# A change to a kernel

A Trainium2 kernel in Tile for eight cores. Each change is traced through the code before it is run; then its result is given, and at the end why.

## The reference

~~~python
import numpy as np
import jax
import jax.numpy as jnp
def _softmax(x, axis=-1):
    return jax.nn.softmax(x, axis=axis)
def _gelu(x):
    return jax.nn.gelu(x, approximate=True)
def _silu(x):
    return jax.nn.silu(x)
def _sigmoid(x):
    return jax.nn.sigmoid(x)
def _layernorm(x, axis=-1, eps=1e-05):
    m = jnp.mean(x, axis=axis, keepdims=True)
    v = jnp.var(x, axis=axis, keepdims=True)
    return (x - m) / jnp.sqrt(v + eps)
def _scatter_add(tgt, idx, src, axis=0):
    return tgt.at[idx].add(src)
def _segment_sum(src, seg, n):
    return jax.ops.segment_sum(src, seg, n)
kernel_name = 'mk_seq_preln_d1_jaxref_r8_d7b363'
def setup_float32(seed: int=0):
    np.random.seed(seed)
    _w = jnp.asarray
    def _L0_attn_setup():
        import jax, jax.numpy as jnp
        import numpy as np
        NUM_HEADS = 16
        DIM = 128
        key = jax.random.key(0)
        kx, kwq, kbq, kwk, kbk = jax.random.split(key, 5)
        B, N, C = (2, 256, DIM)
        s = 1.0 / np.sqrt(C)
        return {'x': jax.random.normal(kx, (B, N, C), dtype=jnp.float32), 'Wq': jax.random.normal(kwq, (C, C), dtype=jnp.float32) * s, 'bq': jax.random.normal(kbq, (C,), dtype=jnp.float32) * 0.01, 'Wk': jax.random.normal(kwk, (C, C), dtype=jnp.float32) * s, 'bk': jax.random.normal(kbk, (C,), dtype=jnp.float32) * 0.01}
    _L0_attn_in = _L0_attn_setup()
    def _L0_ffn_setup():
        import jax, jax.numpy as jnp
        import numpy as np
        D_MODEL = 128
        N_EXPERTS = 8
        TOP_K = 2
        FFN_HIDDEN = 4 * D_MODEL
        key = jax.random.key(0)
        ks = jax.random.split(key, 6)
        def xavier(k, shape):
            fan_in, fan_out = (shape[-2], shape[-1])
            lim = jnp.sqrt(6.0 / (fan_in + fan_out))
            return jax.random.uniform(k, shape, jnp.float32, -lim, lim)
        x = jax.random.normal(ks[0], (4, 256, D_MODEL), jnp.float32)
        w_gate = xavier(ks[1], (N_EXPERTS, D_MODEL))
        W1 = xavier(ks[2], (N_EXPERTS, D_MODEL, FFN_HIDDEN))
        b1 = jnp.zeros((N_EXPERTS, FFN_HIDDEN), jnp.float32)
        W2 = xavier(ks[3], (N_EXPERTS, FFN_HIDDEN, D_MODEL))
        b2 = jnp.zeros((N_EXPERTS, D_MODEL), jnp.float32)
        return {'x': x, 'w_gate': w_gate, 'W1': W1, 'b1': b1, 'W2': W2, 'b2': b2}
    _L0_ffn_in = _L0_ffn_setup()
    _d = {'L0_attn_x': _L0_attn_in['x'], 'L0_attn_Wq': _L0_attn_in['Wq'], 'L0_attn_bq': _L0_attn_in['bq'], 'L0_attn_Wk': _L0_attn_in['Wk'], 'L0_attn_bk': _L0_attn_in['bk'], 'L0_ffn_w_gate': _L0_ffn_in['w_gate'], 'L0_ffn_W1': _L0_ffn_in['W1'], 'L0_ffn_b1': _L0_ffn_in['b1'], 'L0_ffn_W2': _L0_ffn_in['W2'], 'L0_ffn_b2': _L0_ffn_in['b2']}
    _x0 = _d['L0_attn_x']
    _d['L0_attn_x'] = jax.random.normal(jax.random.fold_in(jax.random.key(0), 1), (4, 512, 128), dtype=_x0.dtype)
    del _x0
    return _d
def reference_float32(L0_attn_x, L0_attn_Wq, L0_attn_bq, L0_attn_Wk, L0_attn_bk, L0_ffn_w_gate, L0_ffn_W1, L0_ffn_b1, L0_ffn_W2, L0_ffn_b2):
    def _L0_attn_ref(x, Wq, bq, Wk, bk):
        import jax, jax.numpy as jnp
        import numpy as np
        NUM_HEADS = 16
        DIM = 128
        B, N, C = x.shape
        H = NUM_HEADS
        Dh = C // H
        q = (x @ Wq + bq).reshape(B, N, H, Dh).transpose(0, 2, 1, 3)
        k = (x @ Wk + bk).reshape(B, N, H, Dh).transpose(0, 2, 1, 3)
        v = k
        scale = C ** (-0.5)
        attn = jnp.einsum('bhnd,bhmd->bhnm', q, k) * scale
        attn = jax.nn.softmax(attn, axis=-1)
        out = jnp.einsum('bhnm,bhmd->bhnd', attn, v)
        return out.transpose(0, 2, 1, 3).reshape(B, N, C)
    def _L0_ffn_ref(x, w_gate, W1, b1, W2, b2):
        import jax, jax.numpy as jnp
        import numpy as np
        D_MODEL = 128
        N_EXPERTS = 8
        TOP_K = 2
        FFN_HIDDEN = 4 * D_MODEL
        B, S, D = x.shape
        flat_x = x.reshape(-1, D)
        gate = jax.nn.softmax(flat_x @ w_gate.T, axis=-1)
        topk_scores, topk_idx = jax.lax.top_k(gate, TOP_K)
        cw = (jax.nn.one_hot(topk_idx, N_EXPERTS, dtype=flat_x.dtype) * topk_scores[..., None]).sum(axis=1)
        h = jax.nn.gelu(jnp.einsum('td,edh->teh', flat_x, W1) + b1, approximate=False)
        y = jnp.einsum('teh,ehd->ted', h, W2) + b2
        out = jnp.einsum('ted,te->td', y, cw)
        return out.reshape(B, S, D)
    x = L0_attn_x
    x = x + _L0_attn_ref(_layernorm(x, axis=-1), L0_attn_Wq, L0_attn_bq, L0_attn_Wk, L0_attn_bk)
    x = x + _L0_ffn_ref(_layernorm(x, axis=-1), L0_ffn_w_gate, L0_ffn_W1, L0_ffn_b1, L0_ffn_W2, L0_ffn_b2)
    return x
_drawn_inputs = setup_float32
def setup_float32(seed=0):
    import zlib
    import numpy as np
    out = dict(_drawn_inputs(seed))
    spreads = {'L0_ffn_b1': (0.0, 0.1), 'L0_ffn_b2': (0.0, 0.1)}
    factors = {'L0_attn_bq': 37.686, 'L0_attn_bk': 3.684}
    for name, (base, spread) in spreads.items():
        noise = np.random.default_rng([zlib.crc32(name.encode()), seed]).standard_normal(out[name].shape)
        drawn = base * np.exp(spread * noise) if base else spread * noise
        out[name] = jnp.asarray(drawn.astype(out[name].dtype))
    for name, factor in factors.items():
        out[name] = (out[name] * factor).astype(out[name].dtype)
    return out
def setup_inputs():
    return {k: jnp.asarray(v).astype(jnp.bfloat16) for k, v in setup_float32(0).items()}
def reference(**inputs):
    out = reference_float32(**{k: v.astype(jnp.float32) for k, v in inputs.items()})
    return jax.tree.map(lambda v: v.astype(jnp.bfloat16), out)
~~~

## The kernel

This version passes the check below.

~~~python
import numpy as np
import ml_dtypes
from concourse import mybir, bass
AF = mybir.ActivationFunctionType
ALU = mybir.AluOpType
AX = mybir.AxisListType
ET = mybir.EngineType
BF = mybir.dt.bfloat16
F32 = mybir.dt.float32
SCALE = 128.0 ** -0.5
SAFE = 60.0
EPS = 1e-5
def input_shard_spec():
    return {"L0_attn_x": (("core_a", "core_b"), None, None)}
def kernel(tc, ins, outs):
    nc = tc.nc
    out = outs[0]
    with (
        tc.sbuf_pool(name="cst", bufs=1) as cst,
        tc.sbuf_pool(name="wk", bufs=2) as wk,
        tc.sbuf_pool(name="wkp", bufs=4) as wkp,
        tc.sbuf_pool(name="wkg", bufs=8) as wkg,
        tc.psum_pool(name="ps_s", bufs=2) as ps_s,
        tc.psum_pool(name="ps_a", bufs=2) as ps_a,
        tc.psum_pool(name="ps_m", bufs=2) as ps_m,
    ):
        everyA = cst.tile([128, 8, 128], BF, name="everyA")
        everyB = cst.tile([128, 8, 128], BF, name="everyB")
        mineA = cst.tile([128, 128], BF, name="mineA")
        mineB = cst.tile([128, 128], BF, name="mineB")
        with tc.manual_schedule(engines={ET.PE, ET.Activation, ET.DVE, ET.Pool, ET.SP}):
            dsrc = cst.tile([128, 128], BF, name="dsrc")
            nc.vector.memset(dsrc[:], 1.0)
            ones = dsrc
            epst = cst.tile([128, 1], F32, name="epst")
            nc.vector.memset(epst[:], EPS)
            mhalf = cst.tile([128, 1], F32, name="mhalf")
            nc.vector.memset(mhalf[:], -0.5)
            brow = cst.tile([128, 2, 128], BF, name="brow")
            nc.vector.memset(brow[:], 0.0)
            esc = cst.tile([128, 1], F32, name="esc")
            nc.vector.memset(esc[:], SCALE)
            bqm = cst.tile([128, 544], BF, name="bqm")
            nc.vector.memset(bqm[:], 0.0)
            wqm = cst.tile([128, 544], BF, name="wqm")
            nc.vector.memset(wqm[:], 0.0)
            sel = cst.tile([128, 128], BF, name="sel")
            nc.vector.memset(sel[:], 0.0)
            nc.vector.memset(sel[0:1, :], 1.0)
            half = nc.vector.snap(nc.vector.partition_id() % 2)
            x_sb = cst.tile([128, 2, 2, 128], BF, name="x_sb")
            nc.sync.dma_start(out=x_sb[:], in_=ins["L0_attn_x"][0].rearrange("(h p t) d -> p h t d", h=2, t=2))
            wkq = cst.tile([128, 2, 128], BF, name="wkq")
            c_dr = nc.inline_tensor(np.eye(128, dtype=np.float32).astype(ml_dtypes.bfloat16), name="c_ident")
            ident = cst.tile([128, 128], BF, name="ident")
            nc.sync.dma_start(out=ident[:], in_=c_dr[:, :])
            bkr = brow[:, 0, :]
            nc.sync.dma_start(out=brow[0:1, 1, :], in_=ins["L0_attn_bq"][:].unsqueeze(0))
            nc.sync.dma_start(out=brow[0:1, 0, :], in_=ins["L0_attn_bk"][:].unsqueeze(0))
            nc.sync.dma_start(out=wkq[:, 1, :], in_=ins["L0_attn_Wq"][:, :])
            nc.scalar.preload_act_table_set("natural_log_exp_and_others")
            nc.sync.dma_start(out=wkq[:, 0, :], in_=ins["L0_attn_Wk"][:, :])
            wg = cst.tile([8, 128], BF, name="wg")
            nc.sync.dma_start(out=wg[:], in_=ins["L0_ffn_w_gate"][:, :])
            b2t = cst.tile([8, 128], BF, name="b2t")
            nc.sync.dma_start(out=b2t[:], in_=ins["L0_ffn_b2"][:, :])
            w1 = cst.tile([128, 8, 512], BF, name="w1")
            w1b = cst.tile([128, 8, 512], BF, name="w1b")
            nc.sync.dma_start(out=w1[0:1, :, :], in_=ins["L0_ffn_b1"][:, :].unsqueeze(0))
            for e in (0, 4):
                nc.sync.dma_start(out=w1[1:128, e:e + 4, :], in_=ins["L0_ffn_W1"][e:e + 4, 1:128, :].rearrange("e d h -> d e h"))
                nc.sync.dma_start(out=w1b[1:128, e:e + 4, :], in_=ins["L0_ffn_W1"][e:e + 4, 0, :].unsqueeze(0).to_broadcast([127, 4, 512]))
            w1p = cst.tile([128, 8, 512], BF, name="w1p")
            w2 = cst.tile([128, 8, 4, 128], BF, name="w2")
            nc.sync.dma_start(out=w2[:], in_=ins["L0_ffn_W2"].rearrange("e (c p) d -> p e c d", c=4))
            kT = cst.tile([128, 4, 128], BF, name="kT")
            vaug = cst.tile([128, 4, 16, 10], BF, name="vaug")
            qm = cst.tile([128, 2, 4, 128], BF, name="qm")
            xown = cst.tile([128, 2, 128], F32, name="xown")
            def diag(a):
                return a.rearrange("p (j s) -> p j s", s=136)[:, :, 0:128].rearrange("p j (g c) -> p j g c", c=32)[:, :, :, 0:8]
            nc.gpsimd.memset(vaug[:, :, :, 8:10], 1.0)
            nc.gpsimd.tensor_copy(diag(bqm[0:1, :]), brow[0:1, 1, :].rearrange("p (g j d) -> p j g d", g=4, j=4))
            nc.gpsimd.tensor_copy(diag(wqm[:]), wkq[:, 1, :].rearrange("p (g j d) -> p j g d", g=4, j=4))
            nc.gpsimd.memset(w1b[0:1, :, :], 0.0)
            def xs_v(i):
                return x_sb[:, bass.ds(half if i < 2 else 1 - half, 1), i % 2, :].squeeze(1)
            def dummy(o, n, start=False):
                while n > 0:
                    m = min(n, 512)
                    w = o.shape[-1]
                    m = min(m, w)
                    if m > 128:
                        m -= m % 128
                        nc.tensor.matmul(o[:, 0:m], lhsT=dsrc[:], rhs=dsrc[:].unsqueeze(1).to_broadcast([128, m // 128, 128]),
                                         start=start, stop=True, skip_group_check=True)
                    else:
                        nc.tensor.matmul(o[:, 0:m], lhsT=dsrc[:], rhs=dsrc[:, 0:m], start=start, stop=True, skip_group_check=True)
                    n -= m
            def dummy_ct(o, n):
                for cg in range(4):
                    nc.tensor.matmul(o[32 * cg:32 * cg + 32, 0:n], lhsT=dsrc[:, 0:32],
                                     rhs=dsrc[:, 0:64].unsqueeze(1).to_broadcast([128, n // 64, 64]), start=True, stop=True, skip_group_check=True)
            st = cst.tile([128, 4, 6], F32, name="st")
            mv = cst.tile([128, 4, 2], F32, name="mv")
            lg = cst.tile([128, 4], F32, name="lg")
            rs = cst.tile([128, 4], F32, name="rs")
            xn = cst.tile([128, 4, 128], BF, name="xn")
            xnT = cst.tile([128, 4, 128], BF, name="xnT")
            wup = ps_s.tile([128, 1024], F32, name="s")
            dummy(wup[:, 0:512], 3200, True)
            nc.vector.bn_stats(st[:, 0, :], xs_v(0))
            nc.vector.bn_stats(st[:, 1, :], xs_v(1))
            nc.vector.bn_aggr(mv[:, 0, :], st[:, 0, :])
            nc.scalar.activation(lg[:, 0:1], mv[:, 0, 1:2], AF.Ln, bias=epst[:])
            nc.scalar.activation(rs[:, 0:1], lg[:, 0:1], AF.Exp, scale=-0.5)
            nc.vector.bn_stats(st[:, 2, :], xs_v(2))
            nc.vector.bn_stats(st[:, 3, :], xs_v(3))
            for i in range(1, 4):
                nc.vector.bn_aggr(mv[:, i, :], st[:, i, :])
            nc.scalar.activation(lg[:, 1:4], mv[:, 1:4, 1], AF.Ln, bias=epst[:])
            nc.scalar.activation(rs[:, 1:4], lg[:, 1:4], AF.Exp, scale=-0.5)
            def norm(i):
                nc.vector.tensor_scalar(xn[:, i, :], xs_v(i), mv[:, i, 0:1], rs[:, i:i + 1], op0=ALU.subtract, op1=ALU.mult)
            norm(0)
            def q_proj(pq, j, js, t):
                nc.tensor.matmul(pq[:, j, :], lhsT=wqm[:, 128 * js:128 * js + 128], rhs=xnT[:, t, :],
                                 start=False, stop=True, skip_group_check=True)
            def q_bias(pq, j, js):
                nc.tensor.matmul(pq[:, j, :], lhsT=bqm[:, 128 * js:128 * js + 128], rhs=ones[:],
                                 start=(j == 0), stop=False, skip_group_check=True)
            pq = [ps_a.tile([128, 2, 128], F32, name="acc") for _ in range(2)]
            for b in range(2):
                for j in range(2):
                    q_bias(pq[b], j, 2 * b + j)
            pk = ps_m.tile([128, 2, 128], F32, name="m")
            nc.tensor.matmul(pk[:, 0, :], lhsT=bkr, rhs=ones[:], start=True, stop=False, skip_group_check=True)
            dummy(wup[:, 0:512], 128, True)
            pt0 = ps_m.tile([128, 128], BF, name="m")
            nc.tensor.transpose(pt0[:], xn[:, 0, :], ident[:])
            nc.vector.tensor_copy(xnT[:, 0, :], pt0[:])
            dummy(wup[:, 0:512], 384, True)
            nc.tensor.matmul(pk[:, 0, :], lhsT=wkq[:, 0, :], rhs=xnT[:, 0, :], start=False, stop=True, skip_group_check=True)
            for b in range(2):
                for j in range(2):
                    q_proj(pq[b], j, 2 * b + j, 0)
            norm(1)
            nc.scalar.activation(kT[:, 0, :], pk[:, 0, :], AF.Copy)
            nc.vector.tensor_copy(qm[:, 0, 0:2, :], pq[0][:])
            nc.scalar.activation(qm[:, 0, 2:4, :], pq[1][:], AF.Copy)
            def tile_T(i, n):
                pt = ps_m.tile([128, n, 128], BF, name="m")
                for k in range(n):
                    nc.tensor.transpose(pt[:, k, :], xn[:, i + k, :], ident[:])
                nc.vector.tensor_copy(xnT[:, i:i + n, :], pt[:])
            def tile_K(i, n):
                p = ps_m.tile([128, n, 128], F32, name="m")
                pf = p[:].rearrange("p a b -> p (a b)")
                nc.tensor.matmul(p[:], lhsT=bkr, rhs=ones[:].unsqueeze(1).to_broadcast([128, n, 128]), start=True, stop=False, skip_group_check=True)
                nc.tensor.matmul(pf, lhsT=wkq[:, 0, :], rhs=xnT[:, i:i + n, :].rearrange("p a b -> p (a b)"), start=False, stop=True, skip_group_check=True)
                nc.vector.tensor_copy(kT[:, i:i + n, :], p[:])
            def tile_V(i):
                p = ps_m.tile([128, 128], F32, name="m")
                nc.tensor.matmul(p[:], lhsT=ones[:], rhs=bkr, start=True, stop=False, skip_group_check=True)
                nc.tensor.matmul(p[:], lhsT=xnT[:, i, :], rhs=wkq[:, 0, :], start=False, stop=True, skip_group_check=True)
                nc.vector.tensor_copy(vaug[:, i, :, 0:8], p[:].rearrange("p (h d) -> p h d", d=8))
            def q_B(half_):
                p = ps_m.tile([128, 2, 128], F32, name="m")
                for j in range(2):
                    q_bias(p, j, 2 * half_ + j)
                for j in range(2):
                    q_proj(p, j, 2 * half_ + j, 1)
                nc.vector.tensor_copy(qm[:, 1, 2 * half_:2 * half_ + 2, :], p[:])
            tri = cst.tile([128, 8, 8], F32, name="tri")
            en = cst.tile([128, 8], F32, name="en")
            wg0 = cst.tile([128, 8], F32, name="wg0")
            wgT = cst.tile([128, 8], BF, name="wgT")
            def late_const():
                pt = ps_m.tile([128, 8], BF, name="m")
                nc.tensor.transpose(pt[:], wg[:], ident[0:8, 0:8])
                nc.vector.tensor_copy(wgT[:], pt[:])
            def late_pool():
                nc.gpsimd.memset(tri[:], 0.0)
                for e in range(1, 8):
                    nc.gpsimd.memset(tri[:, e, 0:e], 1.0)
                nc.gpsimd.memset(en[:], float(np.exp(1.0)))
            def late_const2():
                pt = ps_m.tile([128, 8], F32, name="m")
                nc.tensor.matmul(pt[:], lhsT=sel[:], rhs=wgT[:], start=True, stop=True, skip_group_check=True)
                nc.vector.tensor_copy(wg0[:], pt[:])
                nc.vector.memset(wgT[0:1, :], 0.0)
                for t in range(2):
                    nc.vector.memset(xn2c[t][:, 0:1], 1.0)
            xn2c = [cst.tile([128, 128], BF, name="xn2c%d" % t) for t in range(2)]
            POOL_E = (0, 1, 4, 5, 6, 7)
            def prep(e):
                eng = nc.gpsimd if e in POOL_E else nc.vector
                eng.tensor_tensor(out=w1p[:, e, :], in0=w1[:, e, :], in1=w1b[:, e, :], op=ALU.subtract)
            def own_x():
                nc.vector.tensor_copy(xown[:, 0, :], xs_v(0))
                nc.vector.tensor_copy(xown[:, 1, :], xs_v(1))
            batches = [(t, kc, gp) for t in range(2) for kc in range(4) for gp in range(2)]
            DUMMY = {0: 256, 1: 256, 2: 256, 5: 448, 6: 448, 7: 192, 8: 192, 9: 448, 10: 448, 11: 384}
            stiles, ptiles, av, avd = {}, {}, {}, {}
            FB = 8
            def emit_S(i):
                t, kc, gp = batches[i]
                stiles[i] = ps_s.tile([128, 2, 4, 128], F32, name="s")
                mm_S(i)
            def mm_S(i):
                t, kc, gp = batches[i]
                s = stiles[i]
                for g2 in range(2):
                    g = 2 * gp + g2
                    nc.tensor.matmul(s[:, g2, :, :], lhsT=kT[32 * g:32 * g + 32, kc, :], rhs=qm[32 * g:32 * g + 32, t, :, :],
                                     start=True, stop=True, skip_group_check=True)
            def emit_exp(i):
                s = stiles[i]
                p = wkp.tile([128, 8, 128], BF, name="p")
                nc.scalar.activation(p[:], s[:].rearrange("p a b c -> p (a b) c"), AF.Exp, scale=(esc[:] if i > FB else SCALE))
                ptiles[i] = p
            xy = [None, None]
            def av_init(f):
                xy[f] = ps_a.tile([128, 2, 2, 128], F32, name="acc")
                nc.vector.memset(xy[f][:], 0.0)
            def emit_AV(i):
                t, kc, gp = batches[i]
                p = ptiles[i]
                for hh in range(8):
                    cg, j = hh % 4, hh // 4
                    nc.tensor.matmul(xy[gp][32 * cg:32 * cg + 9, t, j, :], lhsT=vaug[:, kc, 8 * gp + 4 * j + cg, 0:9], rhs=p[:, hh, :],
                                     start=False, stop=(kc == 3), skip_group_check=True)
            R = {}
            avs, avt = {}, {}
            def av_copy(t, f):
                if f == 0:
                    avs[t] = wk.tile([128, 4, 128], BF, name="avs")
                nc.vector.tensor_copy(avs[t][:, 2 * f:2 * f + 2, :], xy[f][:, t])
            def av_T(t, f):
                if f == 0:
                    avt[t] = ps_m.tile([128, 4, 128], BF, name="m")
                for j in range(2):
                    nc.tensor.transpose(avt[t][:, 2 * f + j, :], avs[t][:, 2 * f + j, :], ident[:])
            def av_TB():
                avt[1] = ps_m.tile([128, 4, 128], F32, name="m")
                for j in range(4):
                    nc.tensor.matmul(avt[1][:, j, :], lhsT=avs[1][:, j, :], rhs=ident[:], start=(j == 0), stop=False, skip_group_check=True)
            def emit_AVd(i):
                t, kc, gp = batches[i]
                p = ptiles[i]
                for hh in range(8):
                    cg, j = hh % 4, hh // 4
                    nc.tensor.matmul(avt[1][:, 2 * gp + j, 32 * cg:32 * cg + 9], lhsT=p[:, hh, :], rhs=vaug[:, kc, 8 * gp + hh, 0:9],
                                     start=False, stop=True, skip_group_check=True)
            def resid(t):
                x2t = wk.tile([128, 128], F32, name="x2")
                R[t] = {"x2": x2t}
                src = avt[t][:].rearrange("p j (g c) -> p j g c", c=32)
                rc = wk.tile([128, 4, 4], F32, name="rc")
                nc.vector.reciprocal(rc[:], src[:, :, :, 8])
                nc.vector.tensor_tensor(out=x2t[:].rearrange("p (j g c) -> p j g c", j=4, g=4), in0=src[:, :, :, 0:8],
                                        in1=rc[:].unsqueeze(3).to_broadcast([128, 4, 4, 8]), op=ALU.mult)
                nc.vector.tensor_tensor(out=x2t[:], in0=x2t[:], in1=xown[:, t, :], op=ALU.add)
            def ln2_a(t):
                r = R[t]
                st2 = wk.tile([128, 6], F32, name="st2")
                mv2 = wk.tile([128, 2], F32, name="mv2")
                nc.vector.bn_stats(st2[:], r["x2"][:])
                nc.vector.bn_aggr(mv2[:], st2[:])
                rs2 = wk.tile([128, 1], F32, name="rs2")
                ve2 = wk.tile([128, 1], F32, name="ve2")
                nc.vector.tensor_scalar(ve2[:], mv2[:, 1:2], EPS, None, op0=ALU.add)
                nc.gpsimd.tensor_tensor(out=rs2[:], in0=ve2[:], in1=mhalf[:], op=ALU.pow)
                r["mv"], r["rs"] = mv2, rs2
            def ln2_b(t):
                r = R[t]
                r["xn"] = xn2c[t]
                nc.vector.tensor_scalar(xn2c[t][:, 1:128], r["x2"][:, 1:128], r["mv"][:, 0:1], r["rs"][:], op0=ALU.subtract, op1=ALU.mult)
            def xT(t):
                r = R[t]
                p = ps_m.tile([128, 128], BF, name="m")
                nc.tensor.transpose(p[:], r["xn"][:], ident[:])
                r["xT"] = wk.tile([128, 128], BF, name="xn2T")
                nc.vector.tensor_copy(r["xT"][:], p[:])
            def gate_x0(t):
                r = R[t]
                x0 = wk.tile([128, 1], F32, name="x0")
                nc.vector.tensor_scalar(x0[:], r["x2"][:, 0:1], r["mv"][:, 0:1], r["rs"][:], op0=ALU.subtract, op1=ALU.mult)
                r["x0"] = x0
            def gate_pe(t):
                r = R[t]
                r["lgp"] = ps_m.tile([128, 8], F32, name="m")
                nc.tensor.matmul(r["lgp"][:], lhsT=r["xT"][:], rhs=wgT[:], start=True, stop=True, skip_group_check=True)
            def gate_lg(t):
                r = R[t]
                lg2 = wk.tile([128, 8], F32, name="lg2")
                nc.vector.scalar_tensor_tensor(out=lg2[:], in0=wg0[:], scalar=r["x0"][:], in1=r["lgp"][:], op0=ALU.mult, op1=ALU.add)
                mx = wk.tile([128, 1], F32, name="mx")
                nc.vector.reduce_max(mx[:], lg2[:], axis=AX.X)
                ls = wk.tile([128, 8], F32, name="ls")
                nc.vector.tensor_scalar(ls[:], lg2[:], mx[:], None, op0=ALU.subtract)
                ex = wk.tile([128, 8], F32, name="ex")
                nc.gpsimd.tensor_tensor(out=ex[:], in0=en[:], in1=ls[:], op=ALU.pow)
                r["lg"], r["ex"] = lg2, ex
            def gate_rank(t):
                r = R[t]
                e = nc.vector
                lj = r["lg"][:].unsqueeze(1).to_broadcast([128, 8, 8])
                le = r["lg"][:].unsqueeze(2).to_broadcast([128, 8, 8])
                gt = wk.tile([128, 8, 8], F32, name="gt")
                nc.vector.tensor_tensor(out=gt[:], in0=lj, in1=le, op=ALU.is_gt)
                eq = wk.tile([128, 8, 8], F32, name="eq")
                nc.vector.tensor_tensor(out=eq[:], in0=lj, in1=le, op=ALU.is_equal)
                e.tensor_tensor(out=eq[:], in0=eq[:], in1=tri[:], op=ALU.mult)
                e.tensor_tensor(out=gt[:], in0=gt[:], in1=eq[:], op=ALU.add)
                r["gt"] = gt
            def gate_w1(t):
                r = R[t]
                rk = wk.tile([128, 8], F32, name="rk")
                nc.vector.reduce_sum(rk[:], r["gt"][:], axis=AX.X)
                r["rk"] = rk
                sm = wk.tile([128, 1], F32, name="sm")
                nc.vector.reduce_sum(sm[:], r["ex"][:], axis=AX.X)
                rsm = wk.tile([128, 1], F32, name="rsm")
                nc.vector.reciprocal(rsm[:], sm[:])
                r["rsm"] = rsm
            def gate_w2(t):
                r = R[t]
                cw = wk.tile([128, 8], F32, name="cw")
                nc.vector.tensor_scalar(cw[:], r["rk"][:], 1.5, r["rsm"][:], op0=ALU.is_lt, op1=ALU.mult)
                nc.vector.tensor_tensor(out=cw[:], in0=cw[:], in1=r["ex"][:], op=ALU.mult)
                cwb = wk.tile([128, 8], BF, name="cwb")
                nc.gpsimd.tensor_copy(cwb[:], cw[:])
                r["cw"], r["cwb"] = cw, cwb
            def gate_b2a(t):
                r = R[t]
                pc = ps_m.tile([8, 128], BF, name="m")
                nc.tensor.transpose(pc[:], r["cwb"][:], ident[:])
                r["cwT"] = wk.tile([8, 128], BF, name="cwT")
                nc.vector.tensor_copy(r["cwT"][:], pc[:])
            def gate_b2b(t):
                r = R[t]
                r["pb"] = ps_m.tile([128, 128], F32, name="m")
                nc.tensor.matmul(r["pb"][:], lhsT=r["cwT"][:], rhs=b2t[:], start=True, stop=True, skip_group_check=True)
            def comb_b2(t):
                nacc = wk.tile([128, 128], F32, name="accs0")
                nc.vector.tensor_tensor(out=nacc[:], in0=acc[t][0], in1=R[t]["pb"][:], op=ALU.add)
                acc[t][0] = nacc[:]
            def w1_main(h, e, x2T):
                for c in range(4):
                    nc.tensor.matmul(h[:, c, :], lhsT=w1p[:, e, 128 * c:128 * c + 128], rhs=x2T[:],
                                     start=(c == 0), stop=True, skip_group_check=True)
            hA = cst.tile([128, 8, 4, 128], BF, name="hA")
            preh = {}
            def preA(e):
                preA_pe(e)
                preA_dve(e)
            def preA_pe(e):
                h = ps_m.tile([128, 4, 128], F32, name="m")
                w1_main(h, e, R[0]["xT"])
                preh[e] = h
            def preA_dve(e):
                h = preh[e]
                nc.vector.tensor_copy(hA[:, e, :, :], h[:])
            hB = {}
            def w1_q(t, q):
                h = ps_s.tile([128, 2, 4, 128], F32, name="s")
                for e2 in range(2):
                    w1_main(h[:, e2], 2 * q + e2, R[t]["xT"])
                hB[t, q] = h
            def D(n):
                dm = ps_m.tile([128, 512], F32, name="m")
                dummy_ct(dm[:], n)
            kmx = cst.tile([128, 1], F32, name="kmx")
            qmx = cst.tile([128, 3], F32, name="qmx")
            def absmax(dst, src):
                nc.vector.tensor_reduce(dst, src, axis=AX.XY, op=ALU.max, apply_absolute_value=True)
            flag = cst.tile([1, 1], mybir.dt.int32, name="flag")
            fl = {}
            def flag_a():
                ok = wk.tile([128, 3], BF, name="ok")
                nc.vector.tensor_scalar(ok[:], qmx[:], kmx[:], SAFE / (8.0 * SCALE), op0=ALU.mult, op1=ALU.is_le)
                fl["ok"] = ok
            def flag_b():
                pf = ps_m.tile([1, 1], F32, name="m")
                for k in range(3):
                    nc.tensor.matmul(pf[:], lhsT=fl["ok"][:, k:k + 1], rhs=ones[:, 0:1], start=(k == 0), stop=(k == 2), skip_group_check=True)
                nc.vector.tensor_scalar(flag[:], pf[:], 383.5, None, op0=ALU.is_lt)
            def fallback(pend_p):
                v = nc.values_load(flag[:], engines=[ET.PE, ET.DVE, ET.Pool], min_val=0, max_val=1)
                with tc.If(v != 0):
                    ebase = cst.tile([128, 4, 128], F32, name="ebase")
                    nc.vector.memset(ebase[:], float(np.exp(1.0)))
                    hmask = cst.tile([40, 4], F32, name="hmask")
                    nc.vector.reduce_sum(hmask[:], ident[0:40, 0:40].rearrange("p (j s) -> p j s", s=10), axis=AX.X)
                    mrow = cst.tile([128, 128], BF, name="mrow")
                    nc.vector.memset(mrow[:], 0.0)
                    mT = cst.tile([128, 2, 128], BF, name="mT")
                    for t in range(2):
                        for h in range(16):
                            rows = slice(32 * (h // 4), 32 * (h // 4) + 32)
                            sp = ps_m.tile([128, 4, 128], F32, name="m")
                            nc.tensor.matmul(sp[:], lhsT=qm[rows, t, h % 4, :], rhs=kT[rows, :, :], start=True, stop=True, skip_group_check=True)
                            nc.vector.reduce_max(mrow[:, 32 + h:33 + h], sp[:], axis=AX.XY)
                        mp = ps_m.tile([128, 128], BF, name="m")
                        nc.tensor.transpose(mp[:], mrow[:], ident[:])
                        nc.vector.tensor_scalar(mT[:, t, :], mp[:], -1.0, None, op0=ALU.mult)
                    kx = cst.tile([64, 4, 128], BF, name="kx")
                    nc.vector.memset(kx[:], 1.0)
                    for g in range(4):
                        rows = slice(32 * g, 32 * g + 32)
                        nc.vector.tensor_copy(kx[0:32], kT[rows])
                        for t in range(2):
                            rx = wk.tile([64, 4, 128], BF, name="rx")
                            nc.vector.tensor_copy(rx[0:32], qm[rows, t])
                            nc.vector.tensor_tensor(out=rx[32:64], in0=mT[32:64, t, :].unsqueeze(1).to_broadcast([32, 4, 128]),
                                                    in1=ident[32:64, 32 + 4 * g:36 + 4 * g].unsqueeze(2).to_broadcast([32, 4, 128]), op=ALU.mult)
                            fa = xy[0][0:40].rearrange("p a b c -> p (a b) c")
                            for kc in range(4):
                                sp = ps_m.tile([128, 4, 128], F32, name="m")
                                nc.tensor.matmul(sp[:], lhsT=kx[:, kc, :], rhs=rx[:], start=True, stop=True, skip_group_check=True)
                                fs = wk.tile([128, 4, 128], F32, name="fs")
                                nc.vector.tensor_scalar(fs[:], sp[:], SCALE, None, op0=ALU.mult)
                                fp = wk.tile([128, 4, 128], BF, name="fp")
                                nc.gpsimd.tensor_tensor(out=fp[:], in0=ebase[:], in1=fs[:], op=ALU.pow)
                                nc.tensor.matmul(fa, lhsT=vaug[:, kc, 4 * g:4 * g + 4, :], rhs=fp[:], start=(kc == 0), stop=(kc == 3), skip_group_check=True)
                            fb = wk.tile([40, 4, 128], F32, name="fb")
                            nc.vector.tensor_tensor(out=fb[:], in0=fa, in1=hmask[:].unsqueeze(2).to_broadcast([40, 4, 128]), op=ALU.mult)
                            fc = wk.tile([40, 128], BF, name="fc")
                            with nc.allow_low_precision(reason="one nonzero term per sum"):
                                nc.vector.tensor_reduce(fc[:], fb[:].rearrange("p j q -> p q j"), axis=AX.X, op=ALU.add)
                            ft = ps_m.tile([128, 40], BF, name="m")
                            nc.tensor.transpose(ft[:], fc[:], ident[0:40, 0:40])
                            fd = ft[:].rearrange("p (j s) -> p j s", s=10)
                            fr = wk.tile([128, 4], F32, name="fr")
                            nc.vector.reciprocal(fr[:], fd[:, :, 8])
                            fo = wk.tile([128, 4, 8], F32, name="fo")
                            nc.vector.tensor_tensor(out=fo[:], in0=fd[:, :, 0:8], in1=fr[:].unsqueeze(2).to_broadcast([128, 4, 8]), op=ALU.mult)
                            xo = xown[:, t, 32 * g:32 * g + 32].rearrange("p (j c) -> p j c", c=8)
                            nc.vector.tensor_tensor(out=xo, in0=xo, in1=fo[:], op=ALU.add)
                    nc.vector.memset(esc[:], 0.0)
                    nc.vector.memset(vaug[:, :, :, 0:8], 0.0)
                    for i in pend_p:
                        nc.vector.memset(ptiles[i][:], 1.0)
                    nc.vector.tensor_scalar(xown[:, 0, :], xown[:, 0, :], 1.0, None, op0=ALU.subtract)
                    for f in range(2):
                        for t in range(2):
                            nc.vector.memset(xy[f][:, t], 1.0 - t)
            tile_T(1, 1)
            dummy(wup[:, 0:512], 1152, True)
            emit_S(0)
            emit_S(1)
            emit_exp(0)
            norm(2)
            norm(3)
            av_init(0)
            tile_K(1, 1)
            tile_T(2, 2)
            av_init(1)
            tile_K(2, 2)
            steps = {
                2: [lambda: tile_V(0), lambda: absmax(kmx[:], kT[:]), lambda: absmax(qmx[:, 0:1], qm[:, 0])],
                3: [late_pool, lambda: prep(0), lambda: prep(1), lambda: prep(4), lambda: prep(5), lambda: emit_AV(0), lambda: q_B(0), lambda: tile_V(1), lambda: absmax(qmx[:, 1:2], qm[:, 1, 0:2])],
                4: [lambda: emit_AV(1), lambda: q_B(1), lambda: tile_V(2), lambda: absmax(qmx[:, 2:3], qm[:, 1, 2:4]), flag_a],
                5: [lambda: emit_AV(2), lambda: D(256), own_x],
                6: [lambda: emit_AV(3), lambda: D(256), flag_b, lambda: tile_V(3), lambda: prep(2)],
                7: [lambda: emit_AV(4), lambda: D(448), late_const],
                8: [lambda: emit_AV(5), lambda: emit_AV(6), lambda: D(320)],
                9: [lambda: emit_AV(7), lambda: D(384), lambda: fallback([8]), lambda: av_copy(0, 0), lambda: av_copy(0, 1), late_const2],
                10: [lambda: av_T(0, 0), lambda: av_T(0, 1), lambda: resid(0), lambda: ln2_a(0), lambda: prep(6), lambda: prep(7), lambda: emit_AV(8), lambda: D(256)],
                11: [lambda: emit_AV(9), lambda: D(448), lambda: prep(3)],
                12: [lambda: ln2_b(0), lambda: emit_AV(10), lambda: D(448)],
                13: [lambda: emit_AV(11), lambda: xT(0), lambda: D(256)],
                14: [lambda: emit_AV(12), lambda: gate_pe(0), lambda: preA_pe(0), lambda: av_copy(1, 0), lambda: gate_x0(0), lambda: gate_lg(0), lambda: preA_dve(0)],
                15: [lambda: emit_AV(13), lambda: av_copy(1, 1), lambda: preA(1), lambda: gate_rank(0)],
            }
            for i in range(2, 16):
                emit_exp(i - 1)
                emit_S(i)
                for f in steps[i]:
                    f()
            emit_exp(15)
            w1_q(0, 2)
            av_TB()
            emit_AVd(14)
            emit_AVd(15)
            nc.scalar.preload_act_table(AF.Gelu)
            resid(1)
            ln2_a(1)
            gate_w1(0)
            ln2_b(1)
            gate_w2(0)
            y, acc, gel, cnt = {}, {}, {}, [0]
            def gelu_later(t, q):
                return lambda: gelu(t, q)
            def gelu(t, q):
                g = wkg.tile([128, 2, 4, 128], BF, name="ge")
                src = hA[:, 2 * q:2 * q + 2, :, :] if (t == 0 and q == 0) else hB[t, q][:]
                nc.scalar.activation(g[:], src, AF.Gelu)
                gel[t, q] = g
            def w2_q(t, q, split=False):
                g = gel[t, q]
                if split:
                    ya = ps_a.tile([128, 128], F32, name="acc")
                    yb = ps_m.tile([128, 128], F32, name="m")
                    y[t, q] = [ya[:], yb[:]]
                else:
                    pool, nm = ((ps_a, "acc"), (ps_a, "acc"), (ps_m, "m"))[cnt[0] % 3]
                    cnt[0] += 1
                    yt = pool.tile([128, 2, 128], F32, name=nm)
                    y[t, q] = [yt[:, 0, :], yt[:, 1, :]]
                for e2 in range(2):
                    for c in range(4):
                        nc.tensor.matmul(y[t, q][e2], lhsT=g[:, e2, c, :], rhs=w2[:, 2 * q + e2, c, :],
                                         start=((split or e2 == 0) and c == 0), stop=(c == 3), skip_group_check=True)
            def stt(t, q, e2, in1, dst):
                sc = R[t]["cw"][:, 2 * q + e2:2 * q + e2 + 1]
                if in1 is None:
                    nc.vector.tensor_scalar(dst, y[t, q][e2], sc, None, op0=ALU.mult)
                else:
                    nc.vector.scalar_tensor_tensor(out=dst, in0=y[t, q][e2], scalar=sc, in1=in1, op0=ALU.mult, op1=ALU.add)
            def comb(t, q):
                a = acc.setdefault(t, [R[t]["x2"][:], None])
                for e2 in range(2):
                    n = wk.tile([128, 128], F32, name="accs%d" % e2)
                    stt(t, q, e2, a[e2], n[:])
                    a[e2] = n[:]
            def merge(t, mine):
                a = acc[t]
                nc.vector.tensor_tensor(out=mine[:], in0=a[0], in1=a[1], op=ALU.add)
            w1_q(0, 3)
            gelu(0, 2)
            gelu(0, 3)
            w1_q(0, 1)
            gelu(0, 1)
            gelu(0, 0)
            w2_q(0, 2)
            w2_q(0, 3)
            xT(1)
            gate_pe(1)
            gate_x0(1)
            gate_lg(1)
            w1_q(1, 0)
            gelu(1, 0)
            comb(0, 2)
            comb(0, 3)
            w1_q(1, 1)
            gelu(1, 1)
            gate_rank(1)
            w2_q(0, 1)
            gate_b2a(0)
            w2_q(0, 0)
            comb(0, 1)
            gate_b2b(0)
            w1_q(1, 2)
            gelu(1, 2)
            comb_b2(0)
            comb(0, 0)
            merge(0, mineA)
            gate_w1(1)
            gate_w2(1)
            w1_q(1, 3)
            gelu(1, 3)
            w2_q(1, 0)
            gate_b2a(1)
            comb(1, 0)
            w2_q(1, 1)
            gate_b2b(1)
            comb(1, 1)
            comb_b2(1)
            w2_q(1, 2)
            comb(1, 2)
            w2_q(1, 3, True)
            comb(1, 3)
            merge(1, mineB)
        ov = out.rearrange("b (h p t) d -> p (b h) t d", h=2, t=2)
        for t, (mn, ev) in enumerate(((mineA, everyA), (mineB, everyB))):
            with tc.collective(replica_groups=[list(range(8))], shared_outs=[ev[:]], sems=1) as cc:
                (recv,) = cc.sems
                cc.remote_dma_broadcast_einops(ev[:], mn[:], remote_sem=recv, repeat="R p f -> S p R f")
                cc.wait_inc(recv, 16, acquire=[ev[:]])
            nc.sync.dma_start(out=ov[:, :, t, :], in_=ev[:])
~~~

## The check

Each version is built for the chip and then run in the instruction-level simulator with its race detector on. The run must end, and the outputs must be finite and agree with the reference within bounds. A version can fail by a data race, a semaphore race, a deadlock, NaN or inf, wrong values, a read of memory that it has not written, or a refusal by the build. The simulator fills memory that was never written with NaN and refuses most reads of bytes that still belong to an earlier tile. Tile gives a tile its slot at its first write; tiles of one tag take their slots in the order in which the code first writes them, while other ready work may be reordered; a deadlock over slots is found when the kernel is built. The race detector takes semaphore waits and drains, with what follows from them, as order. Queue order serves between TensorE's matmuls and transposes, except in the row-tile case below; on another engine it does not order a compute instruction's write after an earlier compute instruction's read, whatever the distance. It also counts as data races, when nothing orders them, two engines on one PSUM bank and 32-partition quadrant, reads included; two matmuls from different row tiles of one tiling mode into one bank and quadrant; and two Pool instructions in which different Q7 cores both read or both write the same 16 partitions, the cores being counted from each operand's start partition. A wait on an engine's compute instruction covers its earlier compute instructions. Most reads of SBUF or PSUM bytes last written under another tensor's name are refused, padding included.

## Change 1, to the kernel above

~~~diff
--- before.py
+++ after.py
@@ -62,8 +62,7 @@
             nc.sync.dma_start(out=wkq[:, 0, :], in_=ins["L0_attn_Wk"][:, :])
             wg = cst.tile([8, 128], BF, name="wg")
             nc.sync.dma_start(out=wg[:], in_=ins["L0_ffn_w_gate"][:, :])
-            b2t = cst.tile([8, 128], BF, name="b2t")
-            nc.sync.dma_start(out=b2t[:], in_=ins["L0_ffn_b2"][:, :])
+            b2w = cst.tile([128, 8, 128], BF, name="b2w")
             w1 = cst.tile([128, 8, 512], BF, name="w1")
             w1b = cst.tile([128, 8, 512], BF, name="w1b")
             nc.sync.dma_start(out=w1[0:1, :, :], in_=ins["L0_ffn_b1"][:, :].unsqueeze(0))
@@ -83,6 +82,8 @@
             nc.gpsimd.tensor_copy(diag(bqm[0:1, :]), brow[0:1, 1, :].rearrange("p (g j d) -> p j g d", g=4, j=4))
             nc.gpsimd.tensor_copy(diag(wqm[:]), wkq[:, 1, :].rearrange("p (g j d) -> p j g d", g=4, j=4))
             nc.gpsimd.memset(w1b[0:1, :, :], 0.0)
+            nc.gpsimd.memset(b2w[:], 0.0)
+            nc.sync.dma_start(out=b2w[0:1, :, :], in_=ins["L0_ffn_b2"][:, :].unsqueeze(0))
             def xs_v(i):
                 return x_sb[:, bass.ds(half if i < 2 else 1 - half, 1), i % 2, :].squeeze(1)
             def dummy(o, n, start=False):
@@ -171,7 +172,7 @@
                 for j in range(2):
                     q_proj(p, j, 2 * half_ + j, 1)
                 nc.vector.tensor_copy(qm[:, 1, 2 * half_:2 * half_ + 2, :], p[:])
-            tri = cst.tile([128, 8, 8], F32, name="tri")
+            pert = cst.tile([128, 8], F32, name="pert")
             en = cst.tile([128, 8], F32, name="en")
             wg0 = cst.tile([128, 8], F32, name="wg0")
             wgT = cst.tile([128, 8], BF, name="wgT")
@@ -180,9 +181,8 @@
                 nc.tensor.transpose(pt[:], wg[:], ident[0:8, 0:8])
                 nc.vector.tensor_copy(wgT[:], pt[:])
             def late_pool():
-                nc.gpsimd.memset(tri[:], 0.0)
-                for e in range(1, 8):
-                    nc.gpsimd.memset(tri[:, e, 0:e], 1.0)
+                for e in range(8):
+                    nc.gpsimd.memset(pert[:, e:e + 1], 1.0 - e * 2.0 ** -22)
                 nc.gpsimd.memset(en[:], float(np.exp(1.0)))
             def late_const2():
                 pt = ps_m.tile([128, 8], F32, name="m")
@@ -217,7 +217,7 @@
             def emit_exp(i):
                 s = stiles[i]
                 p = wkp.tile([128, 8, 128], BF, name="p")
-                nc.scalar.activation(p[:], s[:].rearrange("p a b c -> p (a b) c"), AF.Exp, scale=(esc[:] if i > FB else SCALE))
+                nc.scalar.activation(p[:], s[:].rearrange("p a b c -> p (a b) c"), AF.Exp, scale=(esc[:] if i == FB + 1 else SCALE))
                 ptiles[i] = p
             xy = [None, None]
             def av_init(f):
@@ -285,7 +285,8 @@
             def gate_x0(t):
                 r = R[t]
                 x0 = wk.tile([128, 1], F32, name="x0")
-                nc.vector.tensor_scalar(x0[:], r["x2"][:, 0:1], r["mv"][:, 0:1], r["rs"][:], op0=ALU.subtract, op1=ALU.mult)
+                nc.gpsimd.tensor_tensor(out=x0[:], in0=r["x2"][:, 0:1], in1=r["mv"][:, 0:1], op=ALU.subtract)
+                nc.gpsimd.tensor_tensor(out=x0[:], in0=x0[:], in1=r["rs"][:], op=ALU.mult)
                 r["x0"] = x0
             def gate_pe(t):
                 r = R[t]
@@ -298,54 +299,25 @@
                 mx = wk.tile([128, 1], F32, name="mx")
                 nc.vector.reduce_max(mx[:], lg2[:], axis=AX.X)
                 ls = wk.tile([128, 8], F32, name="ls")
-                nc.vector.tensor_scalar(ls[:], lg2[:], mx[:], None, op0=ALU.subtract)
+                nc.gpsimd.tensor_tensor(out=ls[:], in0=lg2[:], in1=mx[:].to_broadcast([128, 8]), op=ALU.subtract)
                 ex = wk.tile([128, 8], F32, name="ex")
                 nc.gpsimd.tensor_tensor(out=ex[:], in0=en[:], in1=ls[:], op=ALU.pow)
-                r["lg"], r["ex"] = lg2, ex
-            def gate_rank(t):
-                r = R[t]
-                e = nc.vector
-                lj = r["lg"][:].unsqueeze(1).to_broadcast([128, 8, 8])
-                le = r["lg"][:].unsqueeze(2).to_broadcast([128, 8, 8])
-                gt = wk.tile([128, 8, 8], F32, name="gt")
-                nc.vector.tensor_tensor(out=gt[:], in0=lj, in1=le, op=ALU.is_gt)
-                eq = wk.tile([128, 8, 8], F32, name="eq")
-                nc.vector.tensor_tensor(out=eq[:], in0=lj, in1=le, op=ALU.is_equal)
-                e.tensor_tensor(out=eq[:], in0=eq[:], in1=tri[:], op=ALU.mult)
-                e.tensor_tensor(out=gt[:], in0=gt[:], in1=eq[:], op=ALU.add)
-                r["gt"] = gt
-            def gate_w1(t):
-                r = R[t]
-                rk = wk.tile([128, 8], F32, name="rk")
-                nc.vector.reduce_sum(rk[:], r["gt"][:], axis=AX.X)
-                r["rk"] = rk
+                exq = wk.tile([128, 8], F32, name="exq")
+                nc.gpsimd.tensor_tensor(out=exq[:], in0=ex[:], in1=pert[:], op=ALU.mult)
+                r["ex"], r["exq"] = ex, exq
+            def gate_w(t):
+                r = R[t]
                 sm = wk.tile([128, 1], F32, name="sm")
                 nc.vector.reduce_sum(sm[:], r["ex"][:], axis=AX.X)
+                m8 = wk.tile([128, 8], F32, name="m8")
+                nc.vector.max(m8[:], r["exq"][:])
                 rsm = wk.tile([128, 1], F32, name="rsm")
                 nc.vector.reciprocal(rsm[:], sm[:])
-                r["rsm"] = rsm
-            def gate_w2(t):
-                r = R[t]
                 cw = wk.tile([128, 8], F32, name="cw")
-                nc.vector.tensor_scalar(cw[:], r["rk"][:], 1.5, r["rsm"][:], op0=ALU.is_lt, op1=ALU.mult)
-                nc.vector.tensor_tensor(out=cw[:], in0=cw[:], in1=r["ex"][:], op=ALU.mult)
-                cwb = wk.tile([128, 8], BF, name="cwb")
-                nc.gpsimd.tensor_copy(cwb[:], cw[:])
-                r["cw"], r["cwb"] = cw, cwb
-            def gate_b2a(t):
-                r = R[t]
-                pc = ps_m.tile([8, 128], BF, name="m")
-                nc.tensor.transpose(pc[:], r["cwb"][:], ident[:])
-                r["cwT"] = wk.tile([8, 128], BF, name="cwT")
-                nc.vector.tensor_copy(r["cwT"][:], pc[:])
-            def gate_b2b(t):
-                r = R[t]
-                r["pb"] = ps_m.tile([128, 128], F32, name="m")
-                nc.tensor.matmul(r["pb"][:], lhsT=r["cwT"][:], rhs=b2t[:], start=True, stop=True, skip_group_check=True)
-            def comb_b2(t):
-                nacc = wk.tile([128, 128], F32, name="accs0")
-                nc.vector.tensor_tensor(out=nacc[:], in0=acc[t][0], in1=R[t]["pb"][:], op=ALU.add)
-                acc[t][0] = nacc[:]
+                nc.vector.scalar_tensor_tensor(out=cw[:], in0=r["exq"][:], scalar=m8[:, 1:2], in1=r["ex"][:], op0=ALU.is_ge, op1=ALU.mult)
+                cw2 = wk.tile([128, 8], F32, name="cw2")
+                nc.vector.tensor_scalar(cw2[:], cw[:], rsm[:], None, op0=ALU.mult)
+                r["cw"] = cw2
             def w1_main(h, e, x2T):
                 for c in range(4):
                     nc.tensor.matmul(h[:, c, :], lhsT=w1p[:, e, 128 * c:128 * c + 128], rhs=x2T[:],
@@ -439,6 +411,7 @@
                             xo = xown[:, t, 32 * g:32 * g + 32].rearrange("p (j c) -> p j c", c=8)
                             nc.vector.tensor_tensor(out=xo, in0=xo, in1=fo[:], op=ALU.add)
                     nc.vector.memset(esc[:], 0.0)
+                    nc.vector.memset(qm[:], 0.0)
                     nc.vector.memset(vaug[:, :, :, 0:8], 0.0)
                     for i in pend_p:
                         nc.vector.memset(ptiles[i][:], 1.0)
@@ -466,13 +439,13 @@
                 6: [lambda: emit_AV(3), lambda: D(256), flag_b, lambda: tile_V(3), lambda: prep(2)],
                 7: [lambda: emit_AV(4), lambda: D(448), late_const],
                 8: [lambda: emit_AV(5), lambda: emit_AV(6), lambda: D(320)],
-                9: [lambda: emit_AV(7), lambda: D(384), lambda: fallback([8]), lambda: av_copy(0, 0), lambda: av_copy(0, 1), late_const2],
-                10: [lambda: av_T(0, 0), lambda: av_T(0, 1), lambda: resid(0), lambda: ln2_a(0), lambda: prep(6), lambda: prep(7), lambda: emit_AV(8), lambda: D(256)],
-                11: [lambda: emit_AV(9), lambda: D(448), lambda: prep(3)],
+                9: [lambda: emit_AV(7), lambda: D(384), lambda: fallback([8]), lambda: av_copy(0, 0), lambda: av_copy(0, 1)],
+                10: [lambda: av_T(0, 0), lambda: av_T(0, 1), lambda: resid(0), lambda: ln2_a(0), lambda: prep(6), lambda: prep(7), lambda: emit_AV(8)],
+                11: [lambda: emit_AV(9), lambda: D(448), late_const2, lambda: prep(3)],
                 12: [lambda: ln2_b(0), lambda: emit_AV(10), lambda: D(448)],
-                13: [lambda: emit_AV(11), lambda: xT(0), lambda: D(256)],
-                14: [lambda: emit_AV(12), lambda: gate_pe(0), lambda: preA_pe(0), lambda: av_copy(1, 0), lambda: gate_x0(0), lambda: gate_lg(0), lambda: preA_dve(0)],
-                15: [lambda: emit_AV(13), lambda: av_copy(1, 1), lambda: preA(1), lambda: gate_rank(0)],
+                13: [lambda: emit_AV(11), lambda: xT(0), lambda: D(384)],
+                14: [lambda: emit_AV(12), lambda: preA_pe(0), lambda: gate_pe(0), lambda: av_copy(1, 0), lambda: gate_x0(0), lambda: preA_dve(0)],
+                15: [lambda: emit_AV(13), lambda: av_copy(1, 1), lambda: gate_lg(0), lambda: preA(1)],
             }
             for i in range(2, 16):
                 emit_exp(i - 1)
@@ -487,9 +460,9 @@
             nc.scalar.preload_act_table(AF.Gelu)
             resid(1)
             ln2_a(1)
-            gate_w1(0)
+            gate_w(0)
             ln2_b(1)
-            gate_w2(0)
+            gate_x0(1)
             y, acc, gel, cnt = {}, {}, {}, [0]
             def gelu_later(t, q):
                 return lambda: gelu(t, q)
@@ -498,7 +471,7 @@
                 src = hA[:, 2 * q:2 * q + 2, :, :] if (t == 0 and q == 0) else hB[t, q][:]
                 nc.scalar.activation(g[:], src, AF.Gelu)
                 gel[t, q] = g
-            def w2_q(t, q, split=False):
+            def w2_gen(t, q, split):
                 g = gel[t, q]
                 if split:
                     ya = ps_a.tile([128, 128], F32, name="acc")
@@ -509,10 +482,26 @@
                     cnt[0] += 1
                     yt = pool.tile([128, 2, 128], F32, name=nm)
                     y[t, q] = [yt[:, 0, :], yt[:, 1, :]]
+                if split:
+                    for e2 in range(2):
+                        nc.tensor.matmul(y[t, q][e2], lhsT=ones[:], rhs=b2w[:, 2 * q + e2, :], start=True, stop=False, skip_group_check=True)
+                else:
+                    nc.tensor.matmul(yt[:], lhsT=ones[:], rhs=b2w[:, 2 * q:2 * q + 2, :], start=True, stop=False, skip_group_check=True)
+                yield
                 for e2 in range(2):
                     for c in range(4):
                         nc.tensor.matmul(y[t, q][e2], lhsT=g[:, e2, c, :], rhs=w2[:, 2 * q + e2, c, :],
-                                         start=((split or e2 == 0) and c == 0), stop=(c == 3), skip_group_check=True)
+                                         start=False, stop=(c == 3), skip_group_check=True)
+                yield
+            wgen = {}
+            def w2_b(t, q, split=False):
+                wgen[t, q] = w2_gen(t, q, split)
+                next(wgen[t, q])
+            def w2_m(t, q):
+                next(wgen[t, q])
+            def w2_q(t, q, split=False):
+                w2_b(t, q, split)
+                w2_m(t, q)
             def stt(t, q, e2, in1, dst):
                 sc = R[t]["cw"][:, 2 * q + e2:2 * q + e2 + 1]
                 if in1 is None:
@@ -531,14 +520,15 @@
             w1_q(0, 3)
             gelu(0, 2)
             gelu(0, 3)
+            w2_b(0, 2)
+            w2_b(0, 3)
             w1_q(0, 1)
             gelu(0, 1)
             gelu(0, 0)
-            w2_q(0, 2)
-            w2_q(0, 3)
+            w2_m(0, 2)
             xT(1)
+            w2_m(0, 3)
             gate_pe(1)
-            gate_x0(1)
             gate_lg(1)
             w1_q(1, 0)
             gelu(1, 0)
@@ -546,28 +536,20 @@
             comb(0, 3)
             w1_q(1, 1)
             gelu(1, 1)
-            gate_rank(1)
             w2_q(0, 1)
-            gate_b2a(0)
-            w2_q(0, 0)
             comb(0, 1)
-            gate_b2b(0)
             w1_q(1, 2)
             gelu(1, 2)
-            comb_b2(0)
+            w2_q(0, 0)
+            gate_w(1)
             comb(0, 0)
             merge(0, mineA)
-            gate_w1(1)
-            gate_w2(1)
             w1_q(1, 3)
             gelu(1, 3)
             w2_q(1, 0)
-            gate_b2a(1)
             comb(1, 0)
             w2_q(1, 1)
-            gate_b2b(1)
             comb(1, 1)
-            comb_b2(1)
             w2_q(1, 2)
             comb(1, 2)
             w2_q(1, 3, True)
~~~

### Trace

1. Hunks in order.
 - `b2t` [8,128] and its DMA go; `b2w` [128,8,128] BF comes.
 - Pool memsets `b2w`, then an SP DMA writes `b2w[0:1]`.
 - `tri` becomes `pert` [128,8], with eight column memsets.
 - The exp scale uses `esc` only at `i == FB + 1`.
 - `gate_x0` moves to Pool.
 - `gate_lg` computes `ls` on Pool and adds `exq`.
 - `gate_rank`, `gate_w1`, `gate_w2`, `gate_b2a`, `gate_b2b` and `comb_b2` go; `gate_w` comes with `m8` and `cw2`.
 - The fallback adds `memset(qm[:], 0.0)`.
 - Steps 9 to 15 are reshuffled (`late_const2`, `D`, `gate_pe`, `gate_lg`).
 - `w2_q` becomes a generator with a bias matmul. The tail is reordered.

2. `b2w`: who writes its bytes? `nc.gpsimd.memset(b2w[:], 0.0)` fills all 128 partitions, then the DMA puts [1,8,128] over row 0. It is one tile, so the overlap is tracked and the DMA waits for Pool. Could SP and Pool wait on each other? Pool's earlier copies need `brow` and `wkq`, whose DMAs stand earlier on SP, and `b2w`'s DMA is the last load there. The wait runs one way. PE reads after both writers. In space, 2048 bytes replace 256 per partition; growth is small.

3. Pool neighbours of that memset: `w1b[0:1]` before it, `vaug` and `late_pool` memsets after. Every operand starts at partition 0, so core k serves the same 16 partitions in each. No cross-core pair arises.

4. Bias matmul values: `lhsT=ones[:]` is `dsrc`, all 1.0. Output [m,n] is the sum over p of `b2w[p,..]`, which is row 0, so b2 reaches every token. For q=2, `b2w[:, 4:6, :]` is [128,2,128], 256 columns, matching `yt[:]`. With `start=True` it clears the bank and sets the bits of all 256 columns; the following eight matmuls have `start=False` and add. The Trainium skill's PSUM page states that rule: first matmul clears, later ones add where the bit is set. In the split case `ya` and `yb` are separate banks, each opened by its own `start=True`. Then y·cw equals (hW2+b2)·cw, the reference's formula, so dropping `comb_b2` loses nothing.

5. Generators: `w2_b` runs the body to the first `yield`, `w2_m` to the second. `gel[t, q]` is read on the first `next`. For (0,2) and (0,3) both gelus were already emitted. `yt` is used only in the non-split branch that defines it. Every pair gets exactly one `w2_m`, either directly or through `w2_q`.

6. `acc` slots (2). `cnt` order is (0,2)→acc, (0,3)→acc, (0,1)→m, (0,0)→acc, (1,0)→acc, (1,1)→m, (1,2)→acc, (1,3)→acc+m. Can `w2_b(0, 2)` wait for ever? It needs `xy[0]` released, whose last accessor is `av_copy(1, 0)` in step 14; `xy[1]` ends at step 15's `av_copy(1, 1)`. Both precede. (0,0) needs `comb(0, 2)`, emitted before it; (1,0) needs `comb(0, 3)`, also before; (1,2) needs `comb(0, 0)`; (1,3) needs `comb(1, 0)`. Each release stands earlier in code.

7. `m` slots (2), by hand.
 - Step 10: `avt[0]`, released by `resid(0)`.
 - Step 11: `D(448)`, then `late_const2`, freed by its `wg0` copy.
 - Step 12: D. Step 13: `xT(0)`, freed by its copy, and D(384), six blocks of 64 in a 512 tile.
 - Step 14: `preA_pe(0)`, then `lgp`, taking those two slots.
 - Step 15: DVE runs `gate_lg(0)`, which frees `lgp`; `preA(1)` takes the slot freed by `preA_dve(0)`; `av_TB` takes the one freed from `lgp`.
 - Tail: `xT(1)`, `gate_pe(1)`, (0,1), (1,1), `yb`; `resid(1)` and `preA(1)`'s copy free what the first two need, `gate_lg(1)` and `comb(0, 1)` the rest.
 No cycle appears.

8. `s` slots: w1_q order (0,2),(0,3),(0,1),(1,0),(1,1),(1,2),(1,3). Each third tile waits for the gelu two before it, e.g. (0,1) for `gelu(0, 2)`, emitted earlier. The bias matmuls ahead of `w1_q(0, 1)` wait only for step 6's copies and `b2w`.

9. `late_const2` at step 11: it reads `wgT` from step 7's `late_const`, writes `wg0`, zeroes `wgT[0:1]` and sets column 0 of both `xn2c`. First readers: `xT(0)` in step 13, `gate_pe(0)` in 14, `gate_lg(0)` in 15. `ln2_b(0)` in step 12 writes columns 1:128 only. All writers come first.

10. Gate on Pool: `x0` is x2−mean then times rs, in place, [128,1] F32 in SBUF, so no PSUM operand reaches Pool. The DVE reader of `x0` also reads `lgp`, its one PSUM input. `ls` uses `mx[:].to_broadcast([128, 8])`, a size-1 dim repeated. The same partitions belong to the same core, so the chain x0, ls, ex, exq crosses none; Tile also tracks each dependency.

11. Does the new selection pick two experts? `ex` lies in (0,1] with maximum 1. `pert` is 1−e·2^-22, exact in fp32 since spacing below 1 is 2^-24. Equal scores favour the lower index, as top_k does. `nc.vector.max` gives the eight largest in order; `m8[:,1:2]` is the second, and `is_ge` keeps two. It multiplies the unperturbed `ex`, then `rsm`. Near ties within about 1.7e-6 can flip, very rare over 2048 tokens and small beside the bf16 rounding of the gate inputs. Shapes and dtypes are F32 [128,8] with a [128,1] scalar, all starting at partition 0. `sm` still sums plain `ex`.

12. Fallback: the call sits in iteration 9, after `emit_S(9)` and `emit_exp(8)`. p(8) is set to 1 by `pend_p`; S(9) holds old scores, and `emit_exp(9)` uses `esc`=0, giving 1. S(10) onward is emitted after the block with `qm`=0, so exp(0)=1 at any scale. The old result is reproduced. Are `qm`'s readers finished before its memset? Block matmuls and `rx` copies feed `sp`, which DVE reads before `fo`; S(9) on PE precedes those matmuls, so DVE's waits on `sp` cover it. With the branch skipped, `esc` is SCALE and nothing changes.

13. Leftover names: `tri`, `b2t`, `cwb`, `lg`, `rk`, `gt`, `pb` have no remaining reader. `R[t]["cw"]` is now `cw2`, read by `stt`. `gate_w(0)` precedes `comb(0, 2)`; `gate_w(1)` precedes `comb(1, 0)`. `gate_x0(1)` stands after `ln2_a(1)`, which sets `mv` and `rs`.

14. `accs0` with two bufs: each comb reads the previous and writes the next; `merge(0)` comes before t=1's first. Tag `cw2` has two slots for two live tiles.

15. Weighing: no fault was found. The riskiest new access is PE's read of `b2w` rows 1 to 127 beside the DMA of row 0, closed by `nc.gpsimd.memset(b2w[:], 0.0)` ahead of that DMA. What remains open is the builder's acceptance of `nc.vector.max` and the split open/accumulate groups, whose banks nobody else touches. The forecast is a pass.

Verdict before the run: it passes the check (chance of passing: 86 in 100).

### Result

The version passed the check.

## Why change 1 passed

A near version gave wrong values:

~~~text
AssertionError: relative error 5.138778e-02 > 2e-2
assert 0.051387784822722805 < 0.02
~~~

From that version to this one:

~~~diff
--- before.py
+++ after.py
@@ -73,5 +73,4 @@
             w2 = cst.tile([128, 8, 4, 128], BF, name="w2")
             nc.sync.dma_start(out=w2[:], in_=ins["L0_ffn_W2"].rearrange("e (c p) d -> p e c d", c=4))
-            nc.sync.dma_start(out=b2w[0:1, :, :], in_=ins["L0_ffn_b2"][:, :].unsqueeze(0))
             kT = cst.tile([128, 4, 128], BF, name="kT")
             vaug = cst.tile([128, 4, 16, 10], BF, name="vaug")
@@ -85,4 +84,5 @@
             nc.gpsimd.memset(w1b[0:1, :, :], 0.0)
             nc.gpsimd.memset(b2w[:], 0.0)
+            nc.sync.dma_start(out=b2w[0:1, :, :], in_=ins["L0_ffn_b2"][:, :].unsqueeze(0))
             def xs_v(i):
                 return x_sb[:, bass.ds(half if i < 2 else 1 - half, 1), i % 2, :].squeeze(1)
@@ -440,9 +440,9 @@
                 7: [lambda: emit_AV(4), lambda: D(448), late_const],
                 8: [lambda: emit_AV(5), lambda: emit_AV(6), lambda: D(320)],
-                9: [lambda: emit_AV(7), lambda: D(384), lambda: fallback([8]), lambda: av_copy(0, 0), lambda: av_copy(0, 1), late_const2],
-                10: [lambda: av_T(0, 0), lambda: av_T(0, 1), lambda: resid(0), lambda: ln2_a(0), lambda: prep(6), lambda: prep(7), lambda: emit_AV(8), lambda: D(256)],
-                11: [lambda: emit_AV(9), lambda: D(448), lambda: prep(3)],
+                9: [lambda: emit_AV(7), lambda: D(384), lambda: fallback([8]), lambda: av_copy(0, 0), lambda: av_copy(0, 1)],
+                10: [lambda: av_T(0, 0), lambda: av_T(0, 1), lambda: resid(0), lambda: ln2_a(0), lambda: prep(6), lambda: prep(7), lambda: emit_AV(8)],
+                11: [lambda: emit_AV(9), lambda: D(448), late_const2, lambda: prep(3)],
                 12: [lambda: ln2_b(0), lambda: emit_AV(10), lambda: D(448)],
-                13: [lambda: emit_AV(11), lambda: xT(0), lambda: D(256)],
+                13: [lambda: emit_AV(11), lambda: xT(0), lambda: D(384)],
                 14: [lambda: emit_AV(12), lambda: preA_pe(0), lambda: gate_pe(0), lambda: av_copy(1, 0), lambda: gate_x0(0), lambda: preA_dve(0)],
                 15: [lambda: emit_AV(13), lambda: av_copy(1, 1), lambda: gate_lg(0), lambda: preA(1)],
~~~

The change is most fragile in how `b2w` gets its contents, because two writers on two engines touch row 0. `nc.gpsimd.memset(b2w[:], 0.0)` covers all 128 partitions. `b2w[0:1, :, :]` is then filled from `L0_ffn_b2`, and that DMA stands after the memset. The language's tracking makes a later overlapping write wait for the earlier one, so code order decides what row 0 holds. The deciding rule comes from the code and that tracking, not from the message. Row 0 then holds b2, the other rows zero, and `lhsT=ones[:]` sums the column into every token.

The near version has the same two writes in the other order: the DMA follows the `w2` load and the memset follows it. The memset then clears row 0 and the bias matmul adds zero. No access is unordered and nothing is NaN, so only the comparison objects: `relative error 5.138778e-02 > 2e-2`. The message names no tensor. That b2 is lost follows from the code, and the size fits a b2 drawn as `'L0_ffn_b2': (0.0, 0.1)`. The other lines that differ only move `late_const2`, drop the `D(256)` of step 10 and lengthen that of step 13 to `D(384)`; no output reads the dummy matmuls, and `late_const2` still precedes `xT(0)` in both.

On a chip. No chip run of this version is shown, and a pass in the simulator leaves that open.

The trace in hindsight. Step 2 decided it: it put the memset before the row-0 DMA, and step 15 named that spot as riskiest. Step 3 is false in placing the `vaug` memset after that of `b2w`: it is Pool's first instruction, ahead of the two copies and the `w1b` memset, and only the `late_pool` memsets come after. Its conclusion stands, since all these operands start at partition 0. Step 7 is false in "`gate_lg(1)` and `comb(0, 1)` the rest": the `m` tile of (0,1) takes the slot freed by the copy inside `xT(1)`; `gate_lg(1)` serves (1,1) and `comb(0, 1)` serves `yb`. Still no cycle. Step 13 is true of `lg` only as the key `r["lg"]`: the tile `lg` is still read by the two Exp activations that write `rs`. The pass settles step 15's doubt over `nc.vector.max` and the open bias groups. The fallback reasoning of step 12 is not shown to have been run.

To carry over. When a tile is zeroed in full and one row is then loaded by another engine, check in the code that the load stands after the memset: tracked order makes the reverse free of races yet silently erases the row.
